# A change to a kernel

A Trainium2 kernel in Tile for eight cores. Each change is traced through the code before it is run; then its result is given, and at the end why.

## The inputs

From the reference program:

~~~python
kernel_name = 'mk_conv_preact_d1_conv_nchw256_294fd3'
_drawn_inputs = setup_float32
def setup_float32(seed: int = 0):
    np.random.seed(seed)
    _w = jnp.asarray
    def _rec_inputs():
        import jax
        import jax.numpy as jnp
        _gk = jax.random.key(0)
        x = -0.000125 + 0.9999 * jax.random.normal(jax.random.fold_in(_gk, 1), (32, 256, 64, 64), jnp.float32)
        return x
    x = _rec_inputs()
    def _L0_conv_setup():
        import jax, jax.numpy as jnp
        import numpy as np
        K = 3
        key = jax.random.key(0)
        k1, k2 = jax.random.split(key)
        B, CIN, COUT, L = (32, 256, 256, 64)
        x = jax.random.normal(k1, (B, CIN, L, L), dtype=jnp.float32)
        rng = jnp.sqrt(jnp.asarray(1.0 / (CIN * K * K), dtype=jnp.float32))
        weight = (jax.random.uniform(k2, (COUT, CIN, K, K), dtype=jnp.float32) - 0.5) * 2.0 * rng
        return {'x': x, 'weight': weight}
    _L0_conv_all = _L0_conv_setup()
    _L0_conv_in = {k: v for k, v in _L0_conv_all.items() if k in ('weight', )}
    del _L0_conv_all
    return {
        "x": x,
        "L0_conv_weight": _L0_conv_in["weight"],
    }
def setup_float32(seed=0):
    import zlib
    import numpy as np
    out = dict(_drawn_inputs(seed))
    spreads = {}
    factors = {}
    for name, (base, spread) in spreads.items():
        noise = np.random.default_rng([zlib.crc32(name.encode()), seed]).standard_normal(out[name].shape)
        drawn = base * np.exp(spread * noise) if base else spread * noise
        out[name] = jnp.asarray(drawn.astype(out[name].dtype))
    for name, factor in factors.items():
        out[name] = (out[name] * factor).astype(out[name].dtype)
    return out
def setup_inputs():
    return {k: jnp.asarray(v).astype(jnp.bfloat16) for k, v in setup_float32(0).items()}
~~~

## The kernel

This version passes the check below.

~~~python
import concourse.bass as bass
from concourse import mybir
from concourse.libnrt import ArmIdentity, fabric_of
ET = mybir.EngineType
POOL, SP = ET.Pool, ET.SP
AF = mybir.ActivationFunctionType
OP = mybir.AluOpType
BF = mybir.dt.bfloat16
FH = mybir.dt.float16
F32 = mybir.dt.float32
N = 128
ARMS = [ArmIdentity(k, n=N) for k in range(N)]
PA = {a.logical: a.pa for a in ARMS}
W66 = 66
VP = 2 + 8 * W66 + 2
TORDER = [1, 2, 3, 4, 0, 5]
PLANE = {1: 0, 3: 1, 2: 2, 4: 3, 0: 4, 5: 5}
ESCALE = {0: 1.0, 1: -1.0 / 6, 2: -1.0 / 6, 3: 1.0 / 6, 4: 1.0 / 6, 5: 1.0}
TPOS = {1: 0, 2: 1, 3: 2, 4: 3, 0: 4, 5: 5}
NIMG = 4
SL = 4
NR = 4
UNITS = [(0, 0, 0, 2), (0, 0, 2, 3), (0, 0, 5, 3), (0, 1, 8, 4), (0, 1, 12, 4)]
UNITS += [(i, j // 8, j, NR) for i in range(1, NIMG) for j in range(0, 16, NR)]
FEED = {(2, 1, 0): (3, 2, 7), (2, 1, 1): (4, 2, 8), (3, 0, 0): (5, 6, 11), (3, 0, 1): (6, 6, 12),
        (3, 1, 0): (7, 9, 14), (3, 1, 1): (2, 9, 15)}
FEED_RECV = {7: (2, 1), 11: (3, 0), 14: (3, 1)}
FEED_CREDIT = {5: (3, 0), 9: (3, 1)}
LOADS = {5: (2, 0, 0), 6: (2, 0, 1), 7: (2, 1, 0), 8: (2, 1, 1), 10: (3, 0, 0), 11: (3, 0, 1), 13: (3, 1, 0), 14: (3, 1, 1)}
BG = {0: {5: ["m000", "m001"]}, 1: {5: ["n010"]}, 2: {5: ["n011"]}}
def _bg(k, i, item):
    BG.setdefault(k, {}).setdefault(i, []).append(item)
for _i in range(1, NIMG):
    _k = 8 * _i - 6 - (_i > 1)
    for _d, _p, _t in ((0, 5, "q00"), (1, 5, "q01"), (2, 2, "q10"), (2, 5, "q11"), (2, 5, "s-0"), (3, 2, "s-1"),
                       (4, 0, "r--"), (4, 2, "n00"), (5, 2, "n01"), (6, 2, "n10"), (7, 2, "n11")):
        _bg(_k + _d, _p, _t[0] + str(_i) + _t[1:])
TR = {0: [(1, 0, 2)], 2: [(2, 0, 2)], 4: [(3, 0, 1)], 5: [(3, 1, 1)], 6: [(4, 0, 1)], 7: [(4, 1, 1)],
      8: [(5, 0, 1)], 9: [(5, 1, 1)], 10: [(6, 0, 2)], 12: [(7, 0, 2)]}
for _u in range(8, len(UNITS)):
    TR[2 * _u - 3] = [(_u, 0, 2)]
def input_shard_spec():
    chip = ("core_a", "core_b", "hbm")
    return {"L0_conv_weight": (chip, None, None, None)}
def kernel(tc, ins, outs):
    nc = tc.nc
    x, w, out = ins["x"], ins["L0_conv_weight"], outs[0]
    fab = fabric_of("TRN2")
    act, dve, gps, pe = nc.scalar, nc.vector, nc.gpsimd, nc.tensor
    with (
        tc.sbuf_pool(name="cst", bufs=1) as cst,
        tc.sbuf_pool(name="st", bufs=2) as stp,
                tc.sbuf_pool(name="rs", bufs=5) as rsp,
        tc.psum_pool(name="ps", bufs=8) as psp,
    ):
        recv = [[cst.tile([128, 1024], BF, name=f"recv{r}_{s}") for s in range(SL)] for r in range(7)]
        U = cst.tile([128, 256, 36], BF, name="U")
        xs = [cst.tile([128, 2, 32, 64], BF, name=f"x{i}") for i in range(6)]
        xpad = [cst.tile([128, 2, 36, W66], FH, name=f"xpad{h}") for h in range(2)]
        V = [cst.tile([128, 2, 6, VP], FH, name=f"V{i}") for i in range(2)]
        junk = cst.tile([128, 2048], BF, name="junk")
        tmp = cst.tile([128, 72 * W66], FH, name="tmp")
        Gm = cst.tile([128, 128], F32, name="Gm")
        Gb = cst.tile([128, 128], BF, name="Gb")
        eye = cst.tile([128, 128], BF, name="eye")
        ek = cst.tile([32, 3, 4, 32], BF, name="ek")
        e4 = cst.tile([32, 32], BF, name="e4")
        one = cst.tile([128, 1], F32, name="one")
        xr = {(i, h): xs[(2 * i + h) % 6] for i in range(NIMG) for h in range(2)}
        mbs = cst.tile([128, 4, 6, 256], BF, name="mbs")
        spare = xr[1, 0][:].rearrange("p c a b -> p (c a b)")
        wraw = spare[0:32, 0:2304]
        mine = spare[:, 2304:2304 + 1152]
        stg = cst.tile([128, 2048], BF, name="stg")
        def piece(rank, img, h, cb):
            return x[4 * rank + img, cb * 128:(cb + 1) * 128, h * 32:(h + 1) * 32, :]
        def load(rank, img, h, cbs=(0, 1)):
            for cb in cbs:
                nc.sync.dma_start(xr[img, h][:, cb], piece(rank, img, h, cb))
        def body(cc):
            rs = [[cc.sems[r * SL + s] for s in range(SL)] for r in range(7)]
            cs = [cc.sems[7 * SL + s] for s in range(SL)]
            wsem = cc.sems[8 * SL]
            nc.scalar.dma_start(wraw, w[:, :, :, :].rearrange("o i a b -> o (i a b)"))
            xsem = {(i, h): cc.sems[8 * SL + 1 + 2 * (i - 2) + h] for i in (2, 3) for h in range(2)}
            xcs = cc.sems[8 * SL + 5]
            for arm in tc.SwitchCoreId([SP], n=N):
                for h in range(2):
                    load(arm.logical % 8, 0, h)
            def feed(arm, k):
                rank = arm.logical % 8
                me = arm.pa
                for (i, h, cb), (r, kl, ks) in FEED.items():
                    if r == rank and kl == k:
                        nc.sync.dma_start(stg[:].rearrange("p (a b) -> p a b", b=64), piece(0, i, h, cb))
                    if r == rank and ks == k:
                        t = PA[arm.logical - rank]
                        m = fab.get_dma_mask(me.rid, int(me.se_id), t.rid, int(t.se_id))
                        if i == 3:
                            cc.wait_inc(xcs, 1, block_collective=True)
                        cc.remote_dma(xr[i, h][:, cb].rearrange("p a b -> p (a b)"), stg[:], remote_sem=xsem[i, h],
                                      pid=t.pnc, routing_id=t.rid, dma_engine_mask=m)
                if k in LOADS:
                    i, h, cb = LOADS[k]
                    load(rank, i, h, (cb,))
            def feed_recv(arm, img, h):
                me = arm.pa
                nd = 0
                for cb in range(2):
                    src = PA[arm.logical + FEED[img, h, cb][0]]
                    nd += fab.get_dma_mask(src.rid, int(src.se_id), me.rid, int(me.se_id)).bit_count()
                cc.wait_inc(xsem[img, h], nd, acquire=[xr[img, h][:]])
            def feed_credit(arm, img, h):
                me = arm.pa
                for cb in range(2):
                    src = PA[arm.logical + FEED[img, h, cb][0]]
                    m = fab.get_dma_mask(me.rid, int(me.se_id), src.rid, int(src.se_id))
                    m &= -m
                    cc.remote_sem_update(xcs, pid=src.pnc, routing_id=src.rid, dma_engine_mask=m,
                                         release=[xr[img, h][:]])
            wz = stg[:, 0:512]
            def warm(cnt):
                ps = psp.tile([128, 512], F32, name="M")
                for _ in range(cnt):
                    pe.matmul(ps[:], lhsT=wz[:, 0:128], rhs=wz, start=True, stop=True)
            dve.memset(wz, 0.0)
            dve.memset(one[:], 1.0)
            warm(9)
            act.activation(one[:], one[:], AF.Sqrt)
            gps.memset(eye[:], 1.0)
            gps.affine_select(out=eye[:], in_=eye[:], compare_op=OP.is_equal, fill=0.0, base=0,
                              pattern=[[-1, 128]], channel_multiplier=1)
            gps.memset(Gm[:], 0.125 / 4096)
            g3 = Gm[:].rearrange("p (g e) -> p g e", e=8)
            gps.affine_select(out=g3, in_=g3, compare_op=OP.is_ge, fill=0.0, base=0,
                              pattern=[[-8, 16], [0, 8]], channel_multiplier=1)
            gps.affine_select(out=g3, in_=g3, compare_op=OP.is_ge, fill=0.0, base=7,
                              pattern=[[8, 16], [0, 8]], channel_multiplier=-1)
            coef = [[1, 1, .25, .25], [1, -1, .5, -.5], [1, 1, 1, 1]]
            for ky in range(3):
                for t in range(4):
                    dve.tensor_scalar(ek[:, ky, t, :], eye[0:32, 0:32], float(coef[ky][t]), None, OP.mult)
            dve.tensor_scalar(e4[:], eye[0:32, 0:32], 0.25, None, OP.mult)
            dve.tensor_copy(Gb[:], Gm[:])
            w3 = wraw.rearrange("p (i k) -> p i k", k=9)
            combos = [(a, b) for a in range(2) for b in range(3)]
            for pr in range(3):
                pu = psp.tile([128, 512], F32, name="M")
                for q in range(2):
                    cb, kx = combos[2 * pr + q]
                    lw = [w3[:, cb * 128:(cb + 1) * 128, ky * 3 + kx] for ky in range(3)]
                    o = pu[:, q * 192:(q + 1) * 192]
                    for ky in range(3):
                        pe.matmul(o[:, 0:128], lhsT=lw[ky], rhs=ek[:, ky].rearrange("p t c -> p (t c)"),
                                  start=(ky == 0), stop=(ky == 2))
                    pe.matmul(o[:, 128:160], lhsT=lw[0], rhs=e4[:], start=True, stop=True)
                    pe.matmul(o[:, 160:192], lhsT=lw[2], rhs=eye[0:32, 0:32], start=True, stop=True)
                act.activation(mine.rearrange("p (c m) -> p m c", m=36)[:, 12 * pr:12 * pr + 12, :],
                               pu[:, 0:384].rearrange("p (m c) -> p m c", c=32), AF.Copy)
            inc = cc.remote_dma_broadcast_einops(
                U[:].rearrange("p (r c) m -> p r (c m)", r=8), mine, remote_sem=wsem, repeat="R p f -> S p R f")
            cc.wait_inc(wsem, inc, acquire=[U[:]])
            for arm in tc.SwitchCoreId([SP], n=N):
                rank = arm.logical % 8
                for h in range(2):
                    load(rank, 1, h)
                if rank == 0:
                    load(rank, 2, 0)
            for h in range(2):
                zr = 0 if h == 0 else 33
                gps.memset(xpad[h][:, :, zr, :], 0.0)
                gps.memset(xpad[h][:, :, 34:36, :], 0.0)
                gps.memset(xpad[h][:, :, :, 64:66], 0.0)
            for v in V:
                gps.memset(v[:, :, :, 0:2], 0.0)
                gps.memset(v[:, :, :, VP - 2:VP], 0.0)
                gps.memset(v[:, :, :, NR * W66:NR * W66 + 2], 0.0)
            stat = {}
            def new_stat(img):
                stat[img] = dict(
                    acc=stp.tile([128, 2, 2], F32, name="acc"),
                    sq=stp.tile([128, 2], F32, name="sq"),
                    mean=stp.tile([128, 2], F32, name="mean"),
                    pm={})
            def flat(img, h, cb):
                return xr[img, h][:, cb].rearrange("p a b -> p (a b)")
            def square(img, cb, col, src, on_dve=False, acc=None):
                if img not in stat:
                    new_stat(img)
                a = stat[img]["acc"][:, cb, col:col + 1] if acc is None else acc
                o = junk[:, 0:src.shape[1]]
                if on_dve:
                    dve.scalar_tensor_tensor(tmp[:, 0:src.shape[1]].bitcast(BF), src, 1.0, src, OP.mult, OP.mult, accum_out=a)
                else:
                    act.activation(o, src, AF.Square, accum_out=a)
            def sums(img, h, cb):
                pm = stat[img]["pm"]
                if cb not in pm:
                    pm[cb] = psp.tile([128, 512], F32, name="M")
                src = flat(img, h, cb)
                for q in range(4):
                    pe.matmul(pm[cb][:], lhsT=Gb[:], rhs=src[:, q * 512:(q + 1) * 512],
                              start=(h == 0 and q == 0), stop=(h == 1 and q == 3))
            def mean(img, cb, on_dve=False):
                o = stat[img]["mean"][:, cb:cb + 1]
                if on_dve:
                    dve.tensor_reduce(out=o, in_=stat[img]["pm"][cb][:], op=OP.add, axis=mybir.AxisListType.X)
                else:
                    act.activation(junk[:, 0:512], stat[img]["pm"][cb][:], AF.Copy, accum_out=o)
            def stat_mm(img, rhs, cols):
                s = stat[img]
                s["ps"] = psp.tile([128, 512], F32, name="M")
                pe.matmul(s["ps"][:, 0:cols], lhsT=Gm[:], rhs=rhs, start=True, stop=True)
            def stat_var(img):
                s = stat[img]
                s["var"] = var = stp.tile([128, 2], F32, name="var")
                dve.tensor_tensor(var[:], s["mean"][:], s["mean"][:], OP.mult)
                dve.tensor_tensor(var[:], s["sq"][:], var[:], OP.subtract)
                dve.tensor_scalar(var[:], var[:], 0.0, 1e-5, OP.max, OP.add)
            def stat_rstd(img):
                s = stat[img]
                s["rstd"] = stp.tile([128, 2], F32, name="rstd")
                s["nb"] = stp.tile([128, 2], F32, name="nb")
                act.activation(s["var"][:], s["var"][:], AF.Sqrt)
                dve.reciprocal(s["rstd"][:], s["var"][:])
                dve.scalar_tensor_tensor(s["nb"][:], s["mean"][:], -1.0, s["rstd"][:], OP.mult, OP.mult)
            def norm(img, h, cb, ra, rb, on_dve=False):
                s = stat[img]
                while ra < rb:
                    r0 = ra + 32 * h - 1
                    hh = r0 // 32
                    m = min(rb - ra, 32 * (hh + 1) - r0)
                    o = xpad[h][:, cb, ra:ra + m, 0:64]
                    i = xr[img, hh][:, cb, r0 - 32 * hh:r0 - 32 * hh + m, :]
                    if on_dve:
                        dve.tensor_scalar(o, i, s["rstd"][:, cb:cb + 1], s["nb"][:, cb:cb + 1], OP.mult, OP.add)
                    else:
                        act.activation(o, i, AF.Identity, scale=s["rstd"][:, cb:cb + 1], bias=s["nb"][:, cb:cb + 1])
                    ra += m
            def vslot(ui):
                return V[ui // 2 % 2], 2 + (ui % 2) * NR * W66
            def transform(ui, c0, nb):
                u = UNITS[ui]
                v, vo0 = vslot(ui)
                img, h, j0, n = u
                R = 4 * (j0 - 8 * h)
                cs_ = slice(c0, c0 + nb)
                rows = lambda a: xpad[h][:, cs_, a:a + 4 * n, :]
                quad = lambda t: t.rearrange("p c (j k) w -> p c j k w", k=4)
                fl = lambda t: t.rearrange("p c r w -> p c (r w)")
                fk = lambda t: t.rearrange("p c j k w -> p c j (k w)")
                vo = lambda t: v[:, cs_, t, vo0:vo0 + n * W66].rearrange("p c (j w) -> p c j w", w=W66)
                D = scratch("D", nb, n, 4)
                E = scratch("E", nb, n, 2)
                BA = scratch("BA", nb, n, 2)
                Df = D.rearrange("p c j k w -> p c (j k) w")
                dve.tensor_scalar(fk(E), fk(quad(rows(R + 1))[:, :, :, 0:2]), 4.0, None, OP.mult)
                dve.tensor_tensor(fl(Df), fl(rows(R + 2)), fl(rows(R)), OP.subtract)
                dve.tensor_tensor(fk(BA), fk(quad(rows(R + 3))[:, :, :, 0:2]), fk(E), OP.subtract)
                D2 = scratch("D2", nb, n, 1)[:, :, :, 0, :]
                D4 = scratch("E", nb, n, 2)
                dve.tensor_scalar(D2, D[:, :, :, 1], 2.0, None, OP.mult)
                b, a = BA[:, :, :, 0, :], BA[:, :, :, 1, :]
                dve.tensor_tensor(vo(1), a, b, OP.add)
                dve.tensor_scalar(fk(D4), fk(D[:, :, :, 0:2]), 4.0, None, OP.mult)
                dve.tensor_tensor(vo(2), a, b, OP.subtract)
                dve.tensor_tensor(vo(3), D[:, :, :, 2], D2, OP.add)
                dve.tensor_tensor(vo(4), D[:, :, :, 2], D2, OP.subtract)
                dve.tensor_tensor(vo(0), D[:, :, :, 2], D4[:, :, :, 0], OP.subtract)
                dve.tensor_tensor(vo(5), D[:, :, :, 3], D4[:, :, :, 1], OP.subtract)
            def scratch(name, nb, n, k):
                o = {"D": 0, "E": 32, "BA": 48, "D2": 64}[name] * W66
                return tmp[:, o:o + nb * n * k * W66].rearrange("p (c j k w) -> p c j k w", c=nb, k=k, w=W66)
            late = []
            stage = [0]
            def background(item):
                kind, img, h, cb = item[0], int(item[1]), item[2], int(item[3].replace("-", "0"))
                if kind == "r":
                    stat_rstd(img)
                elif kind == "q":
                    square(img, cb, int(h), flat(img, int(h), cb))
                elif kind == "m":
                    norm(0, 0, cb, 23, 34)
                elif kind == "n":
                    norm(img, int(h), cb, 1 - int(h), 34 - int(h))
                else:
                    for hh in range(2):
                        sums(img, hh, cb)
                    mean(img, cb)
                    if cb == 1:
                        stat_mm(img, stat[img]["acc"][:].rearrange("p c q -> p (c q)"), 4)
                        def fin():
                            ps = stat[img]["ps"][:, 0:4].rearrange("p (c q) -> p c q", q=2)
                            dve.tensor_reduce(out=stat[img]["sq"][:], in_=ps, op=OP.add, axis=mybir.AxisListType.X)
                            stat_var(img)
                        late.append(fin)
            def group(ui, cob, work):
                u = UNITS[ui]
                v, vo0 = vslot(ui)
                img, h, j0, n = u
                mb = mbs[:, stage[0] % 4]
                pst = {}
                def part(t, cb):
                    first = t not in pst
                    if first:
                        pst[t] = psp.tile([128, 512], F32, name="M")
                    o3 = pst[t][:, 0:n * 64].rearrange("p (j w) -> p j w", w=64)
                    if first and t in (0, 5):
                        r = 4 * j0 - 32 * h + (3 if t == 5 else 0)
                        pe.matmul(o3, lhsT=eye[:], rhs=xr[img, h][:, cob, r:r + 4 * n - 3:4, :], start=True, stop=False)
                        first = False
                    for kx in range(3):
                        rhs = v[:, cb, t, vo0 - 1 + kx:vo0 - 1 + kx + n * W66].rearrange("p (j w) -> p j w", w=W66)[:, :, 0:64]
                        pe.matmul(o3, lhsT=U[:, 128 * cob:128 * (cob + 1), cb * 18 + kx * 6 + TPOS[t]],
                                  rhs=rhs, start=(first and kx == 0), stop=(cb == 1 and kx == 2))
                for idx, t in enumerate(TORDER):
                    part(t, 0)
                    part(t, 1)
                    ps = pst[t]
                    act.activation(mb[:, PLANE[t], 0:n * 64], ps[:, 0:n * 64], AF.Copy, scale=ESCALE[t])
                    for item in work.get(idx, ()):
                        background(item)
                return mb
            def output(u, cob, mb):
                img, h, j0, n = u
                F = n * 64
                Wt = tmp[:, 0:7 * 256].bitcast(BF).rearrange("p (k f) -> p k f", k=7)
                res = rsp.tile([128, 1024], BF, name="res")
                dve.tensor_tensor(Wt[:, 0:2, 0:F], mb[:, 0:2, 0:F], mb[:, 2:4, 0:F], OP.add)
                dve.tensor_tensor(Wt[:, 5:7, 0:F], mb[:, 0:2, 0:F], mb[:, 2:4, 0:F], OP.subtract)
                dve.tensor_scalar(Wt[:, 3, 0:F], Wt[:, 1, 0:F], 4.0, None, OP.mult)
                dve.tensor_scalar(Wt[:, 2, 0:F], Wt[:, 6, 0:F], 2.0, None, OP.mult)
                dve.tensor_scalar(Wt[:, 4, 0:F], Wt[:, 6, 0:F], 8.0, None, OP.mult)
                p = Wt[:, 0:1, 0:F].broadcast_to([128, 2, F])
                q = Wt[:, 5:6, 0:F].broadcast_to([128, 2, F])
                dve.tensor_tensor(Wt[:, 1:4:2, 0:F], Wt[:, 1:4:2, 0:F], p, OP.add)
                dve.tensor_tensor(Wt[:, 2:5:2, 0:F], Wt[:, 2:5:2, 0:F], q, OP.add)
                rv = res[:, 0:4 * F].rearrange("p (j k w) -> p k j w", k=4, w=64)
                lr = 4 * j0 - 32 * h
                xv = xr[img, h][:, cob, lr:lr + 4 * n, :].rearrange("p (j k) w -> p k j w", k=4)
                yv = Wt[:, :, 0:F].rearrange("p k (j w) -> p k j w", w=64)
                mv = mb[:, 4:6, 0:F].rearrange("p k (j w) -> p k j w", w=64)
                dve.tensor_tensor(rv[:, 0:4:3], yv[:, 1:5:3], mv, OP.add)
                dve.tensor_tensor(rv[:, 1:3], yv[:, 2:4], xv[:, 1:3], OP.add)
                return res
            def exchange(u, cob, res):
                img, h, j0, n = u
                k = stage[0]
                stage[0] += 1
                s = k % SL
                F = 4 * n * 64
                def dst(r):
                    return out[4 * r + img, cob * 128:(cob + 1) * 128, 4 * j0:4 * (j0 + n), :].rearrange("c a b -> c (a b)")
                for arm in tc.SwitchCoreId([POOL, SP], n=N):
                    rank = arm.logical % 8
                    me = arm.pa
                    if rank == 0:
                        nc.sync.dma_start(dst(0), res[:, 0:F])
                        for r in range(1, 8):
                            src = PA[arm.logical + r]
                            nd = fab.get_dma_mask(src.rid, int(src.se_id), me.rid, int(me.se_id)).bit_count()
                            cc.wait_inc(rs[r - 1][s], nd, acquire=[recv[r - 1][s][:]])
                            nc.sync.dma_start(dst(r), recv[r - 1][s][:, 0:F])
                            if k >= 1 and k - 1 + SL < 2 * len(UNITS):
                                o = (k - 1) % SL
                                m = fab.get_dma_mask(me.rid, int(me.se_id), src.rid, int(src.se_id))
                                m &= -m
                                cc.remote_sem_update(cs[o], pid=src.pnc, routing_id=src.rid, dma_engine_mask=m,
                                                     release=[recv[r - 1][o][:]])
                        if k in FEED_CREDIT:
                            feed_credit(arm, *FEED_CREDIT[k])
                        if k in FEED_RECV:
                            feed_recv(arm, *FEED_RECV[k])
                    else:
                        t = PA[arm.logical - rank]
                        m = fab.get_dma_mask(me.rid, int(me.se_id), t.rid, int(t.se_id))
                        if k >= SL:
                            cc.wait_inc(cs[s], 1, block_collective=True)
                        cc.remote_dma(recv[rank - 1][s][:, 0:F], res[:, 0:F], remote_sem=rs[rank - 1][s],
                                      pid=t.pnc, routing_id=t.rid, dma_engine_mask=m)
                        feed(arm, k)
            bn = stp.tile([128, 8, 6], F32, name="bn", bufs=1)
            m2 = stp.tile([128, 2], F32, name="m2", bufs=1)
            def bns(h):
                for q in range(4):
                    dve.bn_stats(bn[:, 4 * h + q, :], flat(0, h, 0)[:, q * 512:(q + 1) * 512])
            new_stat(0)
            s0 = stat[0]
            col = stp.tile([128, 4], F32, name="col", bufs=1)
            bns(0)
            square(0, 1, 0, flat(0, 0, 1), acc=col[:, 2:3])
            warm(1)
            sums(0, 0, 1)
            warm(3)
            bns(1)
            square(0, 1, 1, flat(0, 1, 1), acc=col[:, 3:4])
            dve.bn_aggr(m2[:], bn[:].rearrange("p a b -> p (a b)"))
            dve.tensor_scalar(col[:, 0:1], m2[:, 0:1], 4096.0, None, OP.mult)
            dve.scalar_tensor_tensor(m2[:, 1:2], m2[:, 0:1], m2[:, 0:1], m2[:, 1:2], OP.mult, OP.add)
            dve.tensor_scalar(col[:, 1:2], m2[:, 1:2], 4096.0, None, OP.mult)
            sums(0, 1, 1)
            mean(0, 1, on_dve=True)
            stat_mm(0, col[:], 4)
            warm(12)
            dve.tensor_reduce(out=s0["sq"][:, 1:2], in_=s0["ps"][:, 2:4], op=OP.add, axis=mybir.AxisListType.X)
            dve.tensor_copy(s0["sq"][:, 0:1], s0["ps"][:, 1:2])
            dve.tensor_copy(s0["mean"][:, 0:1], s0["ps"][:, 0:1])
            stat_var(0)
            stat_rstd(0)
            for cb in range(2):
                norm(0, 0, cb, 1, 11, on_dve=True)
            transform(0, 0, 2)
            for cb in range(2):
                norm(0, 0, cb, 11, 23)
            for ui, u in enumerate(UNITS):
                for cob in range(2):
                    k = stage[0]
                    mb = group(ui, cob, BG.get(k, {}))
                    for tr in TR.get(k, ()):
                        transform(*tr)
                    while late:
                        late.pop(0)()
                    res = output(u, cob, mb)
                    exchange(u, cob, res)
        with tc.collective(
            replica_groups=[list(range(8))],
            shared_outs=[recv[r][s][:] for r in range(7) for s in range(SL)]
            + [U[:].rearrange("p (r c) m -> p r (c m)", r=8)] + [xs[i][:] for i in (0, 1, 5)],
            sems=8 * SL + 6,
        ) as cc:
            with tc.manual_schedule(engines={ET.PE, ET.Activation, ET.DVE, POOL, SP}):
                body(cc)
~~~

## The check

Each version is built for the chip and then run in the instruction-level simulator with its race detector on. The run must end, and the outputs must be finite and agree with the reference within bounds. A version can fail by a data race, a semaphore race, a deadlock, NaN or inf, wrong values, a read of memory that it has not written, or a refusal by the build. The simulator fills memory that was never written with NaN and refuses most reads of bytes that still belong to an earlier tile. Tile gives a tile its slot at its first write; tiles of one tag take their slots in the order in which the code first writes them, while other ready work may be reordered; a deadlock over slots is found when the kernel is built.

## Change 1, to the kernel above

~~~diff
--- before.py
+++ after.py
@@ -22,9 +22,9 @@
 NR = 4
 UNITS = [(0, 0, 0, 2), (0, 0, 2, 3), (0, 0, 5, 3), (0, 1, 8, 4), (0, 1, 12, 4)]
 UNITS += [(i, j // 8, j, NR) for i in range(1, NIMG) for j in range(0, 16, NR)]
-FEED = {(2, 1, 0): (3, 2, 7), (2, 1, 1): (4, 2, 8), (3, 0, 0): (5, 6, 11), (3, 0, 1): (6, 6, 12),
-        (3, 1, 0): (7, 9, 14), (3, 1, 1): (2, 9, 15)}
-FEED_RECV = {7: (2, 1), 11: (3, 0), 14: (3, 1)}
+FEED = {(2, 1, 0): (1, 2, 4), (2, 1, 1): (2, 2, 5), (3, 0, 0): (3, 5, 8), (3, 0, 1): (1, 6, 9),
+        (3, 1, 0): (2, 9, 12), (3, 1, 1): (3, 10, 13)}
+FEED_RECV = {4: (2, 1), 8: (3, 0), 12: (3, 1)}
 FEED_CREDIT = {5: (3, 0), 9: (3, 1)}
 LOADS = {5: (2, 0, 0), 6: (2, 0, 1), 7: (2, 1, 0), 8: (2, 1, 1), 10: (3, 0, 0), 11: (3, 0, 1), 13: (3, 1, 0), 14: (3, 1, 1)}
 BG = {0: {5: ["m000", "m001"]}, 1: {5: ["n010"]}, 2: {5: ["n011"]}}
@@ -83,7 +83,7 @@
             wsem = cc.sems[8 * SL]
             nc.scalar.dma_start(wraw, w[:, :, :, :].rearrange("o i a b -> o (i a b)"))
             xsem = {(i, h): cc.sems[8 * SL + 1 + 2 * (i - 2) + h] for i in (2, 3) for h in range(2)}
-            xcs = cc.sems[8 * SL + 5]
+            xcs = [cc.sems[8 * SL + 5 + h] for h in range(2)]
             for arm in tc.SwitchCoreId([SP], n=N):
                 for h in range(2):
                     load(arm.logical % 8, 0, h)
@@ -97,7 +97,7 @@
                         t = PA[arm.logical - rank]
                         m = fab.get_dma_mask(me.rid, int(me.se_id), t.rid, int(t.se_id))
                         if i == 3:
-                            cc.wait_inc(xcs, 1, block_collective=True)
+                            cc.wait_inc(xcs[h], 1, block_collective=True)
                         cc.remote_dma(xr[i, h][:, cb].rearrange("p a b -> p (a b)"), stg[:], remote_sem=xsem[i, h],
                                       pid=t.pnc, routing_id=t.rid, dma_engine_mask=m)
                 if k in LOADS:
@@ -116,7 +116,7 @@
                     src = PA[arm.logical + FEED[img, h, cb][0]]
                     m = fab.get_dma_mask(me.rid, int(me.se_id), src.rid, int(src.se_id))
                     m &= -m
-                    cc.remote_sem_update(xcs, pid=src.pnc, routing_id=src.rid, dma_engine_mask=m,
+                    cc.remote_sem_update(xcs[h], pid=src.pnc, routing_id=src.rid, dma_engine_mask=m,
                                          release=[xr[img, h][:]])
             wz = stg[:, 0:512]
             def warm(cnt):
@@ -426,7 +426,7 @@
             replica_groups=[list(range(8))],
             shared_outs=[recv[r][s][:] for r in range(7) for s in range(SL)]
             + [U[:].rearrange("p (r c) m -> p r (c m)", r=8)] + [xs[i][:] for i in (0, 1, 5)],
-            sems=8 * SL + 6,
+            sems=8 * SL + 7,
         ) as cc:
             with tc.manual_schedule(engines={ET.PE, ET.Activation, ET.DVE, POOL, SP}):
                 body(cc)
~~~

### Trace

1. The diff by hunk.
 - `FEED` gets new senders, load stages and send stages. It touches `stg` on ranks 1, 2 and 3 and `xs[5]`, `xs[0]`, `xs[1]` on rank 0. `FEED_RECV` becomes 4, 8, 12; `FEED_CREDIT` and `LOADS` stay.
 - `xcs` becomes a list of two semaphores, `cc.sems[8 * SL + 5 + h]`.
 - The sender's wait uses `xcs[h]`.
 - The credit update uses `xcs[h]`.
 - `sems` grows from 38 to 39.

2. Semaphore indices. With SL = 4, `rs` takes 0 to 27, `cs` 28 to 31, `wsem` 32, `xsem` 33 to 36 (`8 * SL + 1 + 2 * (i - 2) + h`), and `xcs` 37 and 38. The declared count is 39, so the last index is inside and none is shared. In `feed`, `h` comes from `for (i, h, cb), (r, kl, ks)`; in `feed_credit` it is the parameter. Both are 0 or 1.

3. Do credits and waits match one for one? At k=5, `FEED_CREDIT` gives (3,0): cb 0 goes to rank 3, cb 1 to rank 1, each raising `xcs[0]` by 1. At k=9, (3,1) goes to rank 2 for cb 0 and rank 3 for cb 1, each raising `xcs[1]`. The waits are rank 3 at k=8 on `xcs[0]`, rank 1 at k=9 on `xcs[0]`, rank 2 at k=12 on `xcs[1]`, and rank 3 at k=13 on `xcs[1]`. Rank 3 is the only sender with two credits, and they arrive on different semaphores, so neither wait can be met by the other's increment. `(2,1)` takes no credit, as `if i == 3` says.

4. The receive counts. `feed_recv` sums `bit_count()` of the mask from `FEED[img, h, cb][0]` to rank 0: ranks 1 and 2 for (2,1), 3 and 1 for (3,0), 2 and 3 for (3,1). The sender's mask in `feed` has the same arguments, sender then rank 0. Each `xsem[img, h]` gets exactly those two transfers, and the wait asks for the whole sum. The Trainium skill's DMA page warns that two DMAs sharing one semaphore make partial counts meaningless; here only the full total is waited for, and nothing increments afterwards. Rank 1 as a peer brings no new mask pair: the loop `for r in range(1, 8)` already forms it both ways.

5. The staging buffer is now reused, the riskiest part. Before, six ranks each used `stg` once. By hand now:
 - rank 1: load k=2, send k=4, load k=6, send k=9.
 - rank 2: load k=2, send k=5, load k=9, send k=12.
 - rank 3: load k=5, send k=8, load k=10, send k=13.
 On every rank the second load stands after the first send in program text, so the data sequence is right. Can the second load overwrite `stg` while the first send still reads it? These two DMAs have no order from the queue alone; a completion wait is needed. `stg` is a tile, `nc.sync.dma_start(stg...)` writes it and `cc.remote_dma(..., stg[:], ...)` reads it, so Tile has a write-after-read edge to turn into a semaphore wait. The same kind of edge carries `res`: `remote_dma` reads it and DVE rewrites the slot five stages later, with only that tracking between, since the `cs` credit wait names no `res` operand. The printed lines thus show no gap. How the local completion of a remote DMA is counted is not printed.

6. Reads of `stg` by `warm`. `wz` is `stg[:, 0:512]`; the last `warm(12)` is traced before the unit loop, and the earliest load is k=2. Those matmuls are tracked readers, and the first load stage is still 2.

7. Rank 0's `xs[5]`, written at k=4 and 5 instead of 7 and 8 without credit. Is there an earlier user on rank 0? `xr[2,1]` is `xs[5]`; the only other index that lands there would be 11, which is beyond NIMG. `spare` is `xr[1,0]`, which is `xs[2]`. Rank 0 issues `load(rank, 2, 0)`, which is `xs[4]`; `LOADS` runs only in the else branch. Nothing on rank 0 touches `xs[5]` before the feed.

8. First reads on rank 0 against the receives. For image 2, `_k` = 9, so "q210" reads (2,1) at k=11; the acquire is at k=4. For image 3, `_k` = 17: "q300" reads (3,0) at k=17 after the acquire at 8, and "q310" reads (3,1) at k=19 after the acquire at 12. Every acquire is traced earlier.

9. Last reads of the old contents. `xs[0]` holds (0,0): units 0 to 2 cover k=0 to 5, and `n010`, `n011` read its last row at k=1 and 2. The credit at k=5 follows `output` of k=5 and releases `xr[3,0]`. `xs[1]` holds (0,1): units 3 and 4 end at k=9, and its credit is issued after that output. Between credit and acquire (k=5 to 8, k=9 to 12) rank 0 reads `xs[1]`, then `xs[2]` and `xs[3]`, never the released buffer. The earlier acquires therefore meet no stale reader.

10. Can rank 0 wait for a sender that waits for rank 0? At k=4 rank 0 waits for rank 1's k=4 and rank 2's k=5 sends. Rank 2's k=5 transfer needs `cs[1]` for stage 1, which rank 0 sends at k=2. At k=8 it waits for rank 3's k=8 and rank 1's k=9: k=9 needs the stage 5 credit, sent at rank 0's k=6, and `xcs[0]` from k=5. At k=12 it waits for k=12 and k=13: k=13 needs the stage 9 credit, sent at k=10, and `xcs[1]` from k=9. Each is sent before the blocking wait. On the sender, the `stg` reload at k=6, 9 or 10 waits only for a send whose credits came earlier. No cycle appears.

11. Non-zero ranks: `LOADS` is untouched; (2,1) loads at k=7 and 8 fill their own `xs[5]`, (3,0) at 10 and 11 after its last use at k=5, (3,1) at 13 and 14 after k=9. The receive acquires exist only in the rank 0 arm.

12. Weighing. Credits, counts, indices, reuse windows and stage order all agree by hand, and splitting `xcs` answers the one new ambiguity, rank 3's two credits. The riskiest new access is the second `nc.sync.dma_start(stg...)` after a `remote_dma` from the same buffer; the tracked tile `stg` closes it as it does `res`. The remaining doubt is that completion tracking across core arms, which would show as a data race. The forecast is a pass.

Verdict before the run: it passes the check (chance of passing: 82 in 100).

### Result

The version passed the check.

## Why change 1 passed

A near version failed with a semaphore race:

~~~text
concourse.bass_interp.WorkerRaceCondition: Worker process crashed during simulation: 4 (exit code 1)
Worker 4 raised bass_rust.SemaphoreRace: core 0 (I-7431) increments semaphore 138:collective_37_88 from 3 to 4 and is ordered neither after Pool's earlier waits for it nor after every update those waits counted: on hardware it may be what one of them saw instead.
~~~

From that version to this one:

~~~diff
--- before.py
+++ after.py
@@ -84,5 +84,5 @@
             nc.scalar.dma_start(wraw, w[:, :, :, :].rearrange("o i a b -> o (i a b)"))
             xsem = {(i, h): cc.sems[8 * SL + 1 + 2 * (i - 2) + h] for i in (2, 3) for h in range(2)}
-            xcs = cc.sems[8 * SL + 5]
+            xcs = [cc.sems[8 * SL + 5 + h] for h in range(2)]
             for arm in tc.SwitchCoreId([SP], n=N):
                 for h in range(2):
@@ -98,5 +98,5 @@
                         m = fab.get_dma_mask(me.rid, int(me.se_id), t.rid, int(t.se_id))
                         if i == 3:
-                            cc.wait_inc(xcs, 1, block_collective=True)
+                            cc.wait_inc(xcs[h], 1, block_collective=True)
                         cc.remote_dma(xr[i, h][:, cb].rearrange("p a b -> p (a b)"), stg[:], remote_sem=xsem[i, h],
                                       pid=t.pnc, routing_id=t.rid, dma_engine_mask=m)
@@ -117,5 +117,5 @@
                     m = fab.get_dma_mask(me.rid, int(me.se_id), src.rid, int(src.se_id))
                     m &= -m
-                    cc.remote_sem_update(xcs, pid=src.pnc, routing_id=src.rid, dma_engine_mask=m,
+                    cc.remote_sem_update(xcs[h], pid=src.pnc, routing_id=src.rid, dma_engine_mask=m,
                                          release=[xr[img, h][:]])
             wz = stg[:, 0:512]
@@ -427,5 +427,5 @@
             shared_outs=[recv[r][s][:] for r in range(7) for s in range(SL)]
             + [U[:].rearrange("p (r c) m -> p r (c m)", r=8)] + [xs[i][:] for i in (0, 1, 5)],
-            sems=8 * SL + 6,
+            sems=8 * SL + 7,
         ) as cc:
             with tc.manual_schedule(engines={ET.PE, ET.Activation, ET.DVE, POOL, SP}):
~~~

The easiest place to break was the credit semaphore. With the new `FEED`, rank 3 sends both `(3, 0, 0)` at k=8 and `(3, 1, 1)` at k=13, so rank 0 credits it twice, at k=5 and at k=9. In the near version both credits raised the one `xcs`, index 8*4+5 = 37, which fits the message's `collective_37`.

Nothing orders the second credit after rank 3's first wait, and by the message it is not ordered after every update that wait counted either. `feed_credit` is tied to rank 0's own uses of `xr[3, 1]` through `release=[xr[img, h][:]]`, and the `cs` credits before it at k=9 release only the stage 8 buffers. Rank 3 sends its stage 8 result before `feed(arm, k)` reaches the wait, and rank 0's `feed_recv` for k=8 holds nothing until `xr[3, 0]` is read. The k=9 increment could therefore be what the k=8 wait saw. The message says this of core 0's step "from 3 to 4". Only rank 3 is credited a second time after a Pool wait on `xcs`. The numbers fit: counts on `xcs` are announced at k=8, 9, 12 and 13, and each join pads the arms that announced less, so rank 3's second credit is its fourth count.

The rule comes from the message: when a core receives two credits on one semaphore and waits for each alone, the second increment must be ordered after the first wait or after every update that wait counted. `xcs[h]` gives rank 3 one credit and one `wait_inc` per semaphore. In the original kernel one `xcs` sufficed, because ranks 5, 6, 7 and 2 each received a single credit.

On a chip. No chip run of this version is shown, and a pass in the simulator leaves that open.

The trace in hindsight. Step 3 decided it: rank 3 is the only sender with two credits, now on different semaphores. It did not say why one semaphore would race, namely that the k=9 credit is ordered neither after the k=8 wait nor after every update that wait counted.

Step 10 is false in "At k=4 rank 0 waits", "At k=8 it waits" and "At k=12 it waits", and so in "Each is sent before the blocking wait": `feed_recv` blocks nothing, and the first tied reads are at k=11, 17 and 19. The blocking waits stand on the senders.

Step 9 is false in "reads `xs[1]`, then `xs[2]` and `xs[3]`": `q201` reads `xs[4]` at k=10 and `q210` reads `xs[5]` at k=11. The released buffer is still untouched.

Step 5 rested on unprinted completion tracking for `stg`; the pass settles that for the simulator.

To carry over. When senders are reassigned so that one core receives two credits and waits for each alone, check that the second increment is ordered after the first wait on that semaphore or after the updates that wait counted; otherwise giving each credit its own, as here, cures it.
